# Scan operand rows padded to fill all 128 partitions: fourth zero part in the DRAM staging tensors, and removal of the on-chip zero fills

A Trainium2 kernel in raw Bass, reviewed for correctness before it was run.

## The reference

~~~python
import numpy as np
import jax
import jax.numpy as jnp
def _softmax(x, axis=-1):
    return jax.nn.softmax(x, axis=axis)
def _gelu(x):
    return jax.nn.gelu(x, approximate=True)
def _silu(x):
    return jax.nn.silu(x)
def _sigmoid(x):
    return jax.nn.sigmoid(x)
def _layernorm(x, axis=-1, eps=1e-05):
    m = jnp.mean(x, axis=axis, keepdims=True)
    v = jnp.var(x, axis=axis, keepdims=True)
    return (x - m) / jnp.sqrt(v + eps)
def _scatter_add(tgt, idx, src, axis=0):
    return tgt.at[idx].add(src)
def _segment_sum(src, seg, n):
    return jax.ops.segment_sum(src, seg, n)
kernel_name = 'mk_prb_d1_jaxref_r8_44defb'
def setup_inputs(seed: int=0):
    np.random.seed(seed)
    _w = jnp.asarray
    def _L0_attn_setup():
        import jax, jax.numpy as jnp
        import numpy as np
        DT_MIN, DT_MAX = (0.001, 0.1)
        EPS = 1e-05
        def rmsnorm(x, w):
            return x * jax.lax.rsqrt(jnp.mean(x * x, axis=-1, keepdims=True) + EPS) * w
        key = jax.random.key(seed)
        ks = jax.random.split(key, 12)
        B, T, D = (1, 256, 128)
        E, N, I, K = (2 * D, 64, 256, 4)
        s = lambda k, sh, fan: jax.random.normal(k, sh, jnp.float32) / np.sqrt(fan).astype(np.float32)
        return {'x': jax.random.normal(ks[0], (B, T, D), jnp.float32), 'input_norm_w': jnp.ones((D,), jnp.float32), 'ffn_norm_w': jnp.ones((D,), jnp.float32), 'in_proj_W': s(ks[1], (D, 2 * E), D), 'conv_W': s(ks[2], (K, 1, E), K), 'conv_b': jnp.zeros((E,), jnp.float32), 'dt_W': s(ks[3], (E, E), E), 'dt_b': jnp.zeros((E,), jnp.float32), 'B_W': s(ks[4], (E, N), E), 'C_W': s(ks[5], (E, N), E), 'A_log': -jnp.log(jnp.arange(1, N + 1, dtype=jnp.float32)), 'out_proj_W': s(ks[6], (E, D), E), 'gate_W': s(ks[7], (D, I), D), 'up_W': s(ks[8], (D, I), D), 'down_W': s(ks[9], (I, D), I)}
    _L0_attn_in = _L0_attn_setup()
    def _L0_ffn_setup():
        import jax, jax.numpy as jnp
        import numpy as np
        import math
        D_IN = 128
        FEATURES = (512, 512, 128)
        BATCH, SEQ = (8, 256)
        def _conn_dense(kernel_bool, x):
            w = jnp.where(kernel_bool, jnp.float32(1.0), jnp.float32(-1.0))
            return x @ w
        key = jax.random.key(seed)
        kx, kk0, kk1, kk2 = jax.random.split(key, 4)
        x = jax.random.normal(kx, (BATCH, SEQ, D_IN), dtype=jnp.float32)
        k0 = jax.random.randint(kk0, (2 * D_IN, FEATURES[0]), 0, 2).astype(jnp.bool_)
        k1 = jax.random.randint(kk1, (FEATURES[0], FEATURES[1]), 0, 2).astype(jnp.bool_)
        k2 = jax.random.randint(kk2, (FEATURES[1], FEATURES[2]), 0, 2).astype(jnp.bool_)
        s0 = jnp.asarray(1.0 / math.sqrt(2 * D_IN), dtype=jnp.float32)
        s1 = jnp.asarray(1.0 / math.sqrt(FEATURES[0]), dtype=jnp.float32)
        s2 = jnp.asarray(1.0 / math.sqrt(FEATURES[1]), dtype=jnp.float32)
        return {'x': x, 'k0': k0, 'k1': k1, 'k2': k2, 's0': s0, 's1': s1, 's2': s2}
    _L0_ffn_in = _L0_ffn_setup()
    _d = {'L0_attn_x': _L0_attn_in['x'], 'L0_attn_input_norm_w': _L0_attn_in['input_norm_w'], 'L0_attn_ffn_norm_w': _L0_attn_in['ffn_norm_w'], 'L0_attn_in_proj_W': _L0_attn_in['in_proj_W'], 'L0_attn_conv_W': _L0_attn_in['conv_W'], 'L0_attn_conv_b': _L0_attn_in['conv_b'], 'L0_attn_dt_W': _L0_attn_in['dt_W'], 'L0_attn_dt_b': _L0_attn_in['dt_b'], 'L0_attn_B_W': _L0_attn_in['B_W'], 'L0_attn_C_W': _L0_attn_in['C_W'], 'L0_attn_A_log': _L0_attn_in['A_log'], 'L0_attn_out_proj_W': _L0_attn_in['out_proj_W'], 'L0_attn_gate_W': _L0_attn_in['gate_W'], 'L0_attn_up_W': _L0_attn_in['up_W'], 'L0_attn_down_W': _L0_attn_in['down_W'], 'L0_ffn_k0': _L0_ffn_in['k0'], 'L0_ffn_k1': _L0_ffn_in['k1'], 'L0_ffn_k2': _L0_ffn_in['k2'], 'L0_ffn_s0': _L0_ffn_in['s0'], 'L0_ffn_s1': _L0_ffn_in['s1'], 'L0_ffn_s2': _L0_ffn_in['s2']}
    _x0 = _d['L0_attn_x']
    _d['L0_attn_x'] = jax.random.normal(jax.random.fold_in(jax.random.key(seed), 1), (8, 512, 128), dtype=_x0.dtype)
    del _x0
    return _d
def reference(L0_attn_x, L0_attn_input_norm_w, L0_attn_ffn_norm_w, L0_attn_in_proj_W, L0_attn_conv_W, L0_attn_conv_b, L0_attn_dt_W, L0_attn_dt_b, L0_attn_B_W, L0_attn_C_W, L0_attn_A_log, L0_attn_out_proj_W, L0_attn_gate_W, L0_attn_up_W, L0_attn_down_W, L0_ffn_k0, L0_ffn_k1, L0_ffn_k2, L0_ffn_s0, L0_ffn_s1, L0_ffn_s2):
    def _L0_attn_ref(x, input_norm_w, ffn_norm_w, in_proj_W, conv_W, conv_b, dt_W, dt_b, B_W, C_W, A_log, out_proj_W, gate_W, up_W, down_W):
        import jax, jax.numpy as jnp
        import numpy as np
        DT_MIN, DT_MAX = (0.001, 0.1)
        EPS = 1e-05
        def rmsnorm(x, w):
            return x * jax.lax.rsqrt(jnp.mean(x * x, axis=-1, keepdims=True) + EPS) * w
        Bsz, T, D = x.shape
        E = in_proj_W.shape[1] // 2
        N = A_log.shape[0]
        normed = rmsnorm(x, input_norm_w)
        xp = normed @ in_proj_W
        x_z, z = (xp[..., :E], xp[..., E:])
        xc = jax.lax.conv_general_dilated(x_z, conv_W, window_strides=(1,), padding='SAME', dimension_numbers=('NWC', 'WIO', 'NWC'), feature_group_count=E) + conv_b
        xc = jax.nn.silu(xc)
        dt = jnp.clip(jax.nn.softplus(xc @ dt_W + dt_b), DT_MIN, DT_MAX)
        Bp = xc @ B_W
        Cp = xc @ C_W
        A = -jnp.exp(A_log)
        def step(h, ins):
            x_t, dt_t, B_t, C_t = ins
            dA = jnp.exp(dt_t[..., None] * A)
            h = dA * h + dt_t[..., None] * B_t[:, None, :] * x_t[..., None]
            y_t = jnp.einsum('ben,bn->be', h, C_t)
            return (h, y_t)
        h0 = jnp.zeros((Bsz, E, N), x.dtype)
        _, y = jax.lax.scan(step, h0, (xc.transpose(1, 0, 2), dt.transpose(1, 0, 2), Bp.transpose(1, 0, 2), Cp.transpose(1, 0, 2)))
        y = y.transpose(1, 0, 2) * jax.nn.silu(z)
        x = x + y @ out_proj_W
        n2 = rmsnorm(x, ffn_norm_w)
        ffn = jax.nn.silu(n2 @ gate_W) * (n2 @ up_W) @ down_W
        return x + ffn
    def _L0_ffn_ref(x, k0, k1, k2, s0, s1, s2):
        import jax, jax.numpy as jnp
        import numpy as np
        import math
        D_IN = 128
        FEATURES = (512, 512, 128)
        BATCH, SEQ = (8, 256)
        def _conn_dense(kernel_bool, x):
            w = jnp.where(kernel_bool, jnp.float32(1.0), jnp.float32(-1.0))
            return x @ w
        h = jnp.concatenate([x, -x], axis=-1)
        h = s0 * _conn_dense(k0, h)
        h = jax.nn.relu(h) * 2
        h = s1 * _conn_dense(k1, h)
        h = jax.nn.relu(h) * 2
        h = s2 * _conn_dense(k2, h)
        return h
    x = L0_attn_x
    xn = _layernorm(x, axis=-1)
    x = x + _L0_attn_ref(xn, L0_attn_input_norm_w, L0_attn_ffn_norm_w, L0_attn_in_proj_W, L0_attn_conv_W, L0_attn_conv_b, L0_attn_dt_W, L0_attn_dt_b, L0_attn_B_W, L0_attn_C_W, L0_attn_A_log, L0_attn_out_proj_W, L0_attn_gate_W, L0_attn_up_W, L0_attn_down_W) + _L0_ffn_ref(xn, L0_ffn_k0, L0_ffn_k1, L0_ffn_k2, L0_ffn_s0, L0_ffn_s1, L0_ffn_s2)
    return x
_drawn_inputs = setup_inputs
def setup_inputs(seed=0):
    import zlib
    import numpy as np
    out = dict(_drawn_inputs(seed))
    spreads = {'L0_attn_input_norm_w': (1.0, 0.2),
     'L0_attn_ffn_norm_w': (1.0, 0.2),
     'L0_attn_conv_b': (0.0, 0.1),
     'L0_attn_dt_b': (0.0, 0.8)}
    factors = {'L0_attn_dt_W': 8.0}
    for name, (base, spread) in spreads.items():
        noise = np.random.default_rng([zlib.crc32(name.encode()), seed]).standard_normal(out[name].shape)
        drawn = base * np.exp(spread * noise) if base else spread * noise
        out[name] = jnp.asarray(drawn.astype(out[name].dtype))
    for name, factor in factors.items():
        out[name] = (out[name] * factor).astype(out[name].dtype)
    return out
~~~

## The kernel before

This version passed the check below.

Parts that the change does not touch are left out, as marked.

~~~python
from contextlib import ExitStack
import concourse.bass as bass
from concourse import mybir
F32 = mybir.dt.float32
BF16 = mybir.dt.bfloat16
U8 = mybir.dt.uint8
ALU = mybir.AluOpType
ACT = mybir.ActivationFunctionType
P = 128
EPS = 1e-5
DT_MIN, DT_MAX = 0.001, 0.1
def mamba_and_binary_mlp_block(nc: bass.Bass, x, norm_w, ffn_w, in_w, conv_w, conv_b, dt_w, dt_b, b_w, c_w,
                               a_log, out_w, gate_w, up_w, down_w, k0, k1, k2, s0, s1, s2, out):
    B, T, D = x.shape
    E = in_w.shape[1] // 2
    N = a_log.shape[0]
    I = gate_w.shape[1]
    H1, H2 = k0.shape[1], k1.shape[1]
    EH = E // P
    IH = I // P
    NJ = T // P
    NP = 3
    Q = B // 2
    TAPS = conv_w.shape[0]
    XB = B // 2
    PAD_L = (TAPS - 1) // 2
    TPAD = T + TAPS - 1
    assert D == P and 2 * N == P and T % P == 0
    TC = 16
    NC = T // TC
    HALF = B // 2
    HQ = Q // 2
    HROW = P // 2
    ROWS = NP * NP * HALF
    RSTEP = 3
    RFIRST = HROW + RSTEP - 1 - RSTEP * (ROWS // 2)
    assert RFIRST > 0 and HROW + HQ - 1 + RSTEP * (ROWS // 2) <= P
    QE = Q * E
    SELF = QE // 2
    RING = 4
    STEPS = 2 * TC
    LAG = 3
    TS = 2
    NDEC = 6
    NACC = 3
    BTS = STEPS // TS
    EARLY = 2
    CYCLE = 3
    assert CYCLE * BTS % NDEC == 0 and CYCLE * STEPS % NACC == 0
    TG = STEPS
    NG = T // TG
    BODIES = T // STEPS
    GT = TG // TC
    GTOK = GT * P
    u_stage = nc.dram_tensor("u_stage", (HQ, HQ, 2, NP, T, E), BF16, kind="Internal").ap()
    dt_stage = nc.dram_tensor("dt_stage", (2, T // TS, Q, TS, E), F32, kind="Internal").ap()
    b_stage = nc.dram_tensor("b_stage", (HQ, HQ, 2, NP, NP, T, 2 * N), BF16, kind="Internal").ap()
    with ExitStack() as ctx:
        def sb(name, shape, dt=F32):
            return ctx.enter_context(nc.sbuf_tensor(name, shape, dt))
        def sem(name):
            return ctx.enter_context(nc.semaphore(name))
        ps = ctx.enter_context(nc.psum_tensor("ps", [P, 8, 512], F32))
        ident = sb("ident", [P, P])
        zero_b = sb("zero_b", [P, E], BF16)
        mhalf = sb("mhalf", [P, NJ])
        w_out = sb("w_out", [P, EH, D])
        w_gate = sb("w_gate", [P, I])
        w_up = sb("w_up", [P, I])
# ... lines 70 to 77 left out
        cb_feat = sb("cb_feat", [P, 2, Q, T])
        b_rows = sb("b_rows", [P, 2, HQ, TC, P], BF16)
        c_cols = sb("c_cols", [P, 2, Q, TC * 2 * TC])
        moving = sb("moving", [P, 2, TC, E], BF16)
        k0_raw = sb("k0_raw", [P, 2, H1], U8)
        k1_raw = sb("k1_raw", [P, H1 // P, H2], U8)
        k2_raw = sb("k2_raw", [P, H2 // P, D], U8)
        wait_mark = sb("wait_mark", [P, 1])
        table_mark = sb("table_mark", [P, 1])
        inv_d = sb("inv_d", [P, NJ])
        eps_t = sb("eps_t", [P, NJ])
        parity = sb("parity", [P, 2])
        first_weights = sem("first_weights")
        weights = sem("weights")
        bin_loaded = sem("bin_loaded")
        chunk_loaded = [sem("chunk_loaded0"), sem("chunk_loaded1")]
        b_loaded = [sem("b_loaded0"), sem("b_loaded1")]
        rows_zeroed = sem("rows_zeroed")
        const_set = sem("const_set")
        const_zero = sem("const_zero")
        const_done = sem("const_done")
        taps_ready = sem("taps_ready")
        x_loaded = [sem(f"x_loaded{k}") for k in range(B // 2)]
        def settle(eng):
            eng.wait_ge(weights, NWEIGHTS)
        def wait_all(eng, waits):
            settle(eng)
            for s, v in waits:
                if not (isinstance(v, int) and v <= 0):
                    eng.wait_ge(s, v)
        c1 = ExitStack()
        x_tok = c1.enter_context(nc.sbuf_tensor("x_tok", [P, XB, NJ, D], F32))
        w_tap = c1.enter_context(nc.sbuf_tensor("w_tap", [P, TAPS, E], F32))
        w_dt = c1.enter_context(nc.sbuf_tensor("w_dt", [P, EH, E], F32))
        cb_raw = c1.enter_context(nc.sbuf_tensor("cb_raw", [P, EH, 2, N], F32))
        w_cb = c1.enter_context(nc.sbuf_tensor("w_cb", [P, EH, 2, P], F32))
        dtb_bc = c1.enter_context(nc.sbuf_tensor("dtb_bc", [P, E], F32))
        conv_bc = c1.enter_context(nc.sbuf_tensor("conv_bc", [P, TAPS, E], F32))
        stats = c1.enter_context(nc.sbuf_tensor("stats", [P, 2, NJ, 6], F32))
        mean_var = c1.enter_context(nc.sbuf_tensor("mean_var", [P, 2, NJ, 2], F32))
        nrm = c1.enter_context(nc.sbuf_tensor("nrm", [P, 6, NJ], F32))
        normed = c1.enter_context(nc.sbuf_tensor("normed", [P, 2, NJ, D], F32))
        xc_feat = c1.enter_context(nc.sbuf_tensor("xc_feat", [P, 2, EH, T], F32))
        soft = c1.enter_context(nc.sbuf_tensor("soft", [P, 3, NJ, E], F32))
        dt_tok = c1.enter_context(nc.sbuf_tensor("dt_tok", [P, 2, NJ, E], F32))
        u_tok = c1.enter_context(nc.sbuf_tensor("u_tok", [P, NJ, E], F32))
        u_rest = c1.enter_context(nc.sbuf_tensor("u_rest", [P, NJ, E], F32))
        b_tok = c1.enter_context(nc.sbuf_tensor("b_tok", [P, NJ, N], F32))
        b_rest = c1.enter_context(nc.sbuf_tensor("b_rest", [P, NJ, N], F32))
        u_parts = c1.enter_context(nc.sbuf_tensor("u_parts", [P, 2, NP, NJ, E], BF16))
        b_parts = c1.enter_context(nc.sbuf_tensor("b_parts", [P, 2, NP, NJ, 2 * N], BF16))
        w_in = c1.enter_context(nc.sbuf_tensor("w_in", [P, 2 * E], F32))
        n_feat = c1.enter_context(nc.sbuf_tensor("n_feat", [P, B, TPAD], F32))
        c1.close()
        first_loads = [
            (w_in[:], in_w),
            (conv_bc[:], conv_w.rearrange("k o e -> o k e").partition_broadcast(P).rearrange("p o k e -> p (o k) e")),
            (nw_col[:], norm_w.unsqueeze(1)),
        ] + [(cb_col[:, h:h + 1], conv_b[h * P:(h + 1) * P].unsqueeze(1)) for h in range(EH)]
        loads = [
            (w_dt[:], dt_w.rearrange("(h p) e -> p h e", p=P)),
# ... lines 139 to 141 left out
            (w_out[:], out_w.rearrange("(h p) d -> p h d", p=P)),
            (w_gate[:], gate_w), (w_up[:], up_w), (w_down[:], down_w.rearrange("(h p) d -> p h d", p=P)),
            (fw_col[:], ffn_w.unsqueeze(1)),
            (a_col[0:P:2, 0:1], a_log.unsqueeze(1)), (a_col[1:P:2, 0:1], a_log.unsqueeze(1)),
            (s_col[:, 0:1], s0.partition_broadcast(P)), (s_col[:, 1:2], s1.partition_broadcast(P)),
            (s_col[:, 2:3], s2.partition_broadcast(P)),
        ]
        NFIRST = 16 * len(first_loads)
        NWEIGHTS = 16 * len(loads)
        tokens_in = x.rearrange("b (p j) d -> p b (j d)", j=NJ)
        x_rows = x_tok[:].rearrange("p b j d -> p b (j d)")
        def product_rows(hq):
            first = RFIRST - 2 + hq
            return slice(first, first + RSTEP * (ROWS - 1) + 1, RSTEP)
        def load_u(sp, t, cb, hq):
            sp.dma_start(moving[product_rows(hq), cb].rearrange("r t e -> r (t e)"),
                         u_stage[hq, :, :, :, bass.ds(t, TC), :].rearrange("f b i t e -> (f b i) (t e)")
                         .unsqueeze(1).broadcast_to([HALF * NP, NP, TC * E])
                         ).then_inc(chunk_loaded[cb], 16)
        def load_b(sp, t, cb, hq):
            sp.dma_start(b_rows[product_rows(hq), cb, hq].rearrange("r t n -> r (t n)"),
                         b_stage[hq, :, :, :, :, bass.ds(t, TC), :].rearrange("f b i j t n -> (f b i j) (t n)")
                         ).then_inc(b_loaded[cb], 16)
        names = ("stats_ready moments_ready rms_ready normed_ready normed_t_ready n_feat_ready "
                 "xc_proj_ready z_proj_ready xc_ready z_ready tok_proj_ready xc_t_ready b_proj_ready c_proj_ready c_ready "
                 "v_ready exp_ready p_ready ln_ready log_err_ready dt0_ready dt_ready u_ready "
                 "b_copied u_split b_split parts_stored0 parts_stored1 dt_stored0 dt_stored1 pads_ready nrm_step "
                 "b_zeroed cb_placed u_hi_ready b_hi_ready u_r1_ready b_r1_ready u_mid_ready b_mid_ready w1_step")
        S = {n: sem(n) for n in names.split()}
        STORES = 2 + NP
        def batches(eng, slot, filling=None):
            def run(q, bb):
                def at(stage, d):
                    sq, sbb = q + (bb + d) // 2, (bb + d) % 2
                    if not isinstance(q, int) or 0 <= sq * 2 + sbb < B:
                        stage(sq, sbb)
                slot(at)
            for s in range(-1, B + 2):
                run(s // 2, s % 2)
                if s == 0 and filling is not None:
                    filling()
        def after(eng, name, n, per=1, back=0):
            if isinstance(n, int) and n - back < 0:
                return
            eng.wait_ge((G if name in G else S)[name], (n - back + 1) * per)
        NRM, BT, XC, DTT, CB, XCT = 0, 1, 2, 4, 6, 6
        ZB = (XC, NRM)
        c2 = ctx.enter_context(ExitStack())
        def pb(name, shape, dt=F32):
            return c2.enter_context(nc.sbuf_tensor(name, shape, dt))
# ... lines 192 to 196 left out
        w2 = pb("w2", [P, H2 // P, D])
        bin_step = sem("bin_step")
        bin_ready = sem("bin_ready")
        a_exp = sem("a_exp")
        a_ready = sem("a_ready")
        x_in = pb("x_in", [P, GT, D])
        y_tok = pb("y_tok", [P, GT, E])
# ... lines 204 to 224 left out
        G = {n: sem(n) for n in names.split()}
        K_STATS, K_MOMENTS, K_RSTD_SUM, K_RSTD, K_SHIFT, K_XN, K_XN_T, K_XN_FEAT = -7, -6, -5, -4, -2, 0, 2, 3
        K_Y_T, K_GATED, K_OUT, K_X1, K_SQUARE, K_RRMS_SUM, K_RRMS, K_BASE, K_N2 = 6, (7, 8), 9, 11, 12, 13, 15, 12, 17
        K_N2_T, K_N2_FEAT = 19, 20
        K_GATE, K_GATE_TANH, K_SILU, K_UP, K_HID = 22, 24, (25, 26), (30, 32), 33
        K_H1, K_H1_RELU = (7, 11), ((9, 10), (13,))
        K_H2, K_H2_RELU = (14, 24), ((22, 23), (32,))
        K_LAST, K_RESULT = 33, 38
# ... lines 233 to 240 left out
        def finish_last(finish):
            for k in range(STEPS):
                finish_groups(finish, BODIES, k)
            for k in range(STEPS, K_RESULT + 1):
                finish(NG - 1, k)
        def columns(ap, part, steps):
            n = ap.shape[-1] // len(steps)
            return ap[:, part * n:(part + 1) * n]
        def share(items, part, parts):
            return items[part * len(items) // parts:(part + 1) * len(items) // parts]
        start_zeroed = sem("start_zeroed")
        dt_loaded = [sem(f"dt_loaded{j}") for j in range(NDEC)]
        decay_ready = sem("decay_ready")
        self_decayed = [sem(f"self_decayed{p}") for p in range(Q // 2)]
        acc_decayed = sem("acc_decayed")
        self_input = sem("self_input")
        acc_state = sem("acc_state")
        self_state = [sem(f"self_state{p}") for p in range(Q // 2)]
        acc_copied = sem("acc_copied")
        contracted = sem("contracted")
        y_kept = sem("y_kept")
        c_placed = sem("c_placed")
        SELFP, FA, ACCP, YP, FB = 0, 2, 3, 6, 7
        LOADS = HQ
# ... lines 265 to 274 left out
        def acc_bank(m, k):
            return ACCP + (m * STEPS + k) % NACC
        def dec_slot(m, k):
            return (m * BTS + k // TS) % NDEC
        def dec_loads(m, r, k):
            return r * (CYCLE * BTS // NDEC) + (m * BTS + k // TS) // NDEC + 1
        def known(t):
            return isinstance(t, int)
        def wait_step(eng, s, t):
            if known(t) and t < 0:
                return
            eng.wait_ge(s, t + 1)
        with nc.Block() as block:
            @block.sync
            def _(sp):
                sp.dma_start(x_rows[:, 0:2], tokens_in[:, 0:2]).then_inc(x_loaded[0], 16)
                for dst, src in first_loads:
                    sp.dma_start(dst, src, allow_slow_non_contiguous=True).then_inc(first_weights, 16)
                for dst, src in loads:
                    sp.dma_start(dst, src, allow_slow_non_contiguous=True).then_inc(weights, 16)
                sp.dma_start(x_rows[:, 2:XB], tokens_in[:, 2:XB]).then_inc(x_loaded[1], 16)
                for dst, src in ((k0_raw, k0), (k1_raw, k1), (k2_raw, k2)):
                    sp.dma_start(dst[:], src.rearrange("(h p) f -> p h f", p=P)).then_inc(bin_loaded, 16)
                def load_dt(c, slot, waits):
                    wait_all(sp, waits)
                    for bb in range(2):
                        sp.dma_start(decay[bb:P:2, slot].rearrange("n q t e -> n (q t e)"),
                                     dt_stage[bb, bass.ds(c, 1)].rearrange("c q t e -> c (q t e)")
                                     .broadcast_to([N, Q * TS * E])
                                     ).then_inc(dt_loaded[slot], 16)
                def store(q, bb):
                    n = q * 2 + bb
                    wait_all(sp, [(S["dt_ready"], n + 1)])
                    sp.dma_start(dt_stage[bb, :, q].rearrange("(p c) s e -> p c (s e)", s=TS, p=P),
                                 dt_tok[:, bb].rearrange("p (c s) e -> p c (s e)", s=TS)
                                 ).then_inc(S[f"dt_stored{bb}"], 16)
                    for at, (parts, stage, i0, i1, ready) in enumerate(
                            [(u_parts, u_stage[q % HQ, q // HQ, bb], 0, 2, "u_mid_ready")]
                            + [(b_parts, b_stage[q % HQ, q // HQ, bb, i], 0, NP, "b_split") for i in range(NP)]
                            + [(u_parts, u_stage[q % HQ, q // HQ, bb], 2, 3, "u_split")]):
                        if n == B - 1 and at == 1:
                            sp.wait_ge(S["u_ready"], B)
                            sp.wait_ge(S["xc_t_ready"], B)
                            for e in range(2):
                                sp.wait_ge(S[f"dt_stored{e}"], Q * 16)
                            for c in range(EARLY):
                                load_dt(c, c, [])
                        wait_all(sp, [(S[ready], n + 1)])
                        sp.dma_start(stage[i0:i1].rearrange("i (p j) e -> p i (j e)", j=NJ),
                                     parts[:, bb, i0:i1].rearrange("p i j e -> p i (j e)")
                                     ).then_inc(S[f"parts_stored{bb}"], 16)
                for q in range(Q):
                    for bb in range(2):
                        n = q * 2 + bb
                        if n < B - XB and n % 2 == 0:
                            sp.wait_ge(S["normed_ready"], n + 2)
                            sp.dma_start(x_rows[:, n:n + 2], tokens_in[:, XB + n:XB + n + 2]
                                         ).then_inc(x_loaded[(XB + n) // 2], 16)
                        store(q, bb)
                sp.wait_ge(rows_zeroed, 2)
                for bb in range(2):
                    sp.wait_ge(S[f"parts_stored{bb}"], Q * (16 * STORES))
                for hq in range(HQ):
                    load_u(sp, 0, 0, hq)
                    load_b(sp, 0, 0, hq)
                for c in range(EARLY, NDEC):
                    load_dt(c, c, [])
                for hq in range(HQ):
                    load_u(sp, TC, 1, hq)
                    load_b(sp, TC, 1, hq)
                sp.wait_ge(S["z_ready"], B)
                def load_tokens(g):
# ... lines 347 to 356 left out
                def body(i, m, last=False):
                    t0 = i * STEPS
                    def next_dt(*done):
                        for k in done:
                            if not (last and k // TS + NDEC - 1 >= BTS):
                                load_dt(i * BTS + k // TS + NDEC - 1, (m * BTS + k // TS - 1) % NDEC,
                                        [(self_state[1], t0 + k)])
                    first = known(i) and i == 0
                    if not first:
                        wait_all(sp, [(acc_state, t0 + 1)])
                        load_u(sp, t0 + TC, 1, 0)
                        load_b(sp, t0 + TC, 1, 0)
                    next_dt(*range(TS, 5, TS))
                    if not first:
                        load_u(sp, t0 + TC, 1, 1)
                        load_b(sp, t0 + TC, 1, 1)
# ... lines 373 to 394 left out
                store(NG - 1)
                sp.wait_ge(G["f_stored"], 16 * GT * NG)
            @block.gpsimd
            def _(pool):
                nc.gpsimd.memset(ident[:], 0.0).then_inc(const_zero, 1)
                nc.gpsimd.memset(mhalf[:], -0.5)
                nc.gpsimd.memset(inv_d[:], 1.0 / D)
                nc.gpsimd.memset(eps_t[:], EPS).then_inc(const_set, 1)
                pool.wait_ge(const_zero, 1)
                nc.gpsimd.affine_select(out=ident[:], in_=ident[:], compare_op=ALU.not_equal, fill=1.0, base=0,
                                        pattern=[[-1, P]], channel_multiplier=1).then_inc(const_done, 1)
                nc.gpsimd.memset(zero_b[:], 0.0)
                nc.gpsimd.memset(n_feat[:, :, 0:PAD_L], 0.0)
                nc.gpsimd.memset(n_feat[:, :, PAD_L + T:TPAD], 0.0).then_inc(S["pads_ready"], 1)
                pool.wait_ge(const_set, 1)
                def norms(q, bb):
                    n = q * 2 + bb
                    after(pool, "moments_ready", n)
                    after(pool, "normed_ready", n, back=1)
                    var = mean_var[:, bb, :, 1]
                    steps = [
                        lambda: nc.gpsimd.tensor_tensor(nrm[:, 0], var, eps_t[:], ALU.add),
                        lambda: nc.gpsimd.tensor_tensor(nrm[:, 1], nrm[:, 0], mhalf[:], ALU.pow),
                        lambda: nc.gpsimd.tensor_tensor(nrm[:, 2], var, nrm[:, 1], ALU.mult),
                        lambda: nc.gpsimd.tensor_tensor(nrm[:, 3], nrm[:, 2], nrm[:, 1], ALU.mult),
                        lambda: nc.gpsimd.tensor_tensor(nrm[:, 3], nrm[:, 3], eps_t[:], ALU.add),
                        lambda: nc.gpsimd.tensor_tensor(nrm[:, 4], nrm[:, 3], mhalf[:], ALU.pow),
                    ]
                    for k, step in enumerate(steps):
                        step().then_inc(S["nrm_step"], 1)
                        pool.wait_ge(S["nrm_step"], n * len(steps) + k + 1)
                    nc.gpsimd.tensor_tensor(nrm[:, 5], nrm[:, 4], nrm[:, 1], ALU.mult).then_inc(S["rms_ready"], 1)
                def log_err(q, bb):
                    n = q * 2 + bb
                    if n == B - 1:
                        return
                    after(pool, "p_ready", n)
                    after(pool, "dt0_ready", n, back=1)
                    nc.gpsimd.tensor_tensor(soft[:, 2], soft[:, 2], soft[:, 1], ALU.subtract
                                            ).then_inc(S["log_err_ready"], 1)
                def first_rest(q, bb):
                    n = q * 2 + bb
                    if n == B - 1:
                        return
                    after(pool, "u_hi_ready", n)
                    after(pool, "u_split", n, back=1)
                    nc.gpsimd.tensor_tensor(u_rest[:], u_tok[:], u_parts[:, bb, 0], ALU.subtract
                                            ).then_inc(S["u_r1_ready"], 1)
                def second_rest(q, bb):
                    n = q * 2 + bb
                    if n == B - 1:
                        return
                    after(pool, "u_mid_ready", n)
                    nc.gpsimd.tensor_tensor(u_parts[:, bb, 2], u_rest[:], u_parts[:, bb, 1], ALU.subtract
                                            ).then_inc(S["u_split"], 1)
                def slot(at):
                    at(norms, 1)
                    at(first_rest, -2)
                    at(log_err, -1)
                    at(second_rest, -2)
                def prepare_scan():
                    nc.gpsimd.memset(b_parts[:], 0.0).then_inc(S["b_zeroed"], 1)
                    pool.wait_ge(weights, NWEIGHTS)
                    for bb in range(2):
                        for kind in range(2):
                            m = nc.gpsimd.tensor_copy(w_cb[:, :, bb, (bb + kind) % 2:P:2], cb_raw[:, :, kind])
                    m.then_inc(S["cb_placed"], 1)
                    nc.gpsimd.memset(moving[:, 0], 0.0)
                    nc.gpsimd.memset(b_rows[:, 0], 0.0).then_inc(rows_zeroed, 1)
                batches(pool, slot, prepare_scan)
                def decay_self(i, k, m):
                    t = i * STEPS + k
                    if k % 2 == 0:
                        pool.wait_ge(decay_ready, i * (STEPS // 2) + k // 2 + 1)
                    if known(t) and t == 0:
                        pool.wait_ge(start_zeroed, 1)
                    for p in range(HQ):
                        wait_step(pool, self_state[p], t - 1)
                        nc.gpsimd.tensor_tensor(decayed[:, p], decay[:, dec_slot(m, k), p, k % TS, :],
                                                state[:, (k - 1) % RING, p * E:(p + 1) * E], ALU.mult
                                                ).then_inc(self_decayed[p], 1)
                def finish(g, k):
                    if k == K_RSTD_SUM:
                        after(pool, "f_mv_ready", g)
                        after(pool, "f_xn_ready", g, back=1)
                        nc.gpsimd.tensor_tensor(f_nrm[:, 0], f_mv[:, :, 1], eps_t[:, 0:GT], ALU.add
                                                ).then_inc(G["f_rstd_sum"], 1)
                    if k == K_RSTD:
                        after(pool, "f_rstd_sum", g)
                        nc.gpsimd.tensor_tensor(f_nrm[:, 1], f_nrm[:, 0], mhalf[:, 0:GT], ALU.pow
                                                ).then_inc(G["f_rstd_ready"], 1)
                    if k == K_RRMS_SUM:
                        after(pool, "f_sumsq_ready", g)
                        after(pool, "f_n2_ready", g, back=1)
                        nc.gpsimd.tensor_tensor(f_nrm[:, 2], sumsq[:], inv_d[:, 0:GT], ALU.mult
                                                ).then_inc(G["f_mean_square"], 1)
                        after(pool, "f_mean_square", g)
                        nc.gpsimd.tensor_tensor(f_nrm[:, 2], f_nrm[:, 2], eps_t[:, 0:GT], ALU.add
                                                ).then_inc(G["f_rrms_sum"], 1)
                    if k == K_RRMS:
                        after(pool, "f_rrms_sum", g)
                        nc.gpsimd.tensor_tensor(f_nrm[:, 3], f_nrm[:, 2], mhalf[:, 0:GT], ALU.pow
                                                ).then_inc(G["f_rrms_ready"], 1)
                    if k == K_BASE:
                        after(pool, "f_x1_ready", g)
                        after(pool, "f_result", g, back=1)
                        nc.gpsimd.tensor_tensor(base[:], x_in[:], x1[:], ALU.add).then_inc(G["f_base"], 1)
                def step(i, k, m, r):
                    decay_self(i, k, m)
# ... lines 504 to 507 left out
            def _(pe):
# ... lines 509 to 551 left out
                def bc_products(q, bb):
# ... lines 553 to 560 left out
                    def transpose_xc(tokens):
                        for j in tokens:
                            for h in range(EH):
                                m = nc.tensor.transpose(
                                    ps[:, XCT + j // 2, (j % 2) * E + h * P:(j % 2) * E + (h + 1) * P],
                                    xc_feat[:, bb, h, j:T:NJ], ident[:])
                        return m
                    transpose_xc(range(NJ // 2, NJ))
                    after(pe, "b_copied", n, back=1)
# ... lines 570 to 593 left out
                def rows(f):
                    return slice(f * HROW, (f + 1) * HROW)
                def acc_matmul(m, k, p):
                    cb, kk = (k // TC) % 2, k % TC
                    return nc.tensor.matmul(ps[:, acc_bank(m, k), p * E:(p + 1) * E],
                                            b_rows[rows(1), cb, p, kk, :], moving[rows(1), cb, kk, :],
                                            start=False, stop=False, skip_group_check=True)
                def self_matmul(k, p):
                    cb, kk = (k // TC) % 2, k % TC
                    return nc.tensor.matmul(ps[:, SELFP + k % 2, p * E:(p + 1) * E], b_rows[rows(0), cb, p, kk, :],
                                            moving[rows(0), cb, kk, :], start=True, stop=True)
                def wait_chunk(i, k):
                    cb, kk = (k // TC) % 2, k % TC
                    if kk == 0:
                        pe.wait_ge(chunk_loaded[cb], (i + k // STEPS + 1) * (16 * LOADS))
                        pe.wait_ge(b_loaded[cb], (i + k // STEPS + 1) * (16 * HQ))
                def self_first():
                    wait_chunk(0, 0)
                    for p in range(HQ):
                        m = self_matmul(0, p)
                    m.then_inc(self_input, 1)
                def products(i, k, m):
# ... lines 616 to 620 left out
                    wait_step(pe, acc_decayed, t)
                    for p in range(HQ):
                        acc = acc_matmul(m, k, p)
                        if p == HQ - 1:
                            acc.then_inc(acc_state, 1)
                        if ahead:
                            own = self_matmul(k + 1, p)
                            if p == HQ - 1:
                                own.then_inc(self_input, 1)
                def contract(i, k):
                    t = i * STEPS + k
                    if known(t) and t < 0:
                        return
                    cb, kk = (k // TC) % 2, k % TC
                    if kk == 0:
# ... lines 636 to 744 left out
            def _(act):
# ... lines 746 to 784 left out
                def first_parts(q, bb):
# ... lines 786 to 788 left out
                    if not (isinstance(q, int) and q == 0):
                        act.wait_ge(S[f"parts_stored{bb}"], q * (16 * STORES))
                    for kind, tok, parts, ready in (("u", u_tok, u_parts, "u_ready"),
                                                    ("b", b_tok, b_parts, "b_copied")):
                        after(act, ready, n)
                        nc.scalar.copy(half(kind, parts, bb, 0), tok[:]).then_inc(S[kind + "_hi_ready"], 1)
                def half(kind, parts, bb, i):
                    return parts[:, bb, i, :, bb:P:2] if kind == "b" else parts[:, bb, i]
                def second_parts(q, bb):
                    n = q * 2 + bb
                    if isinstance(n, int) and n == B - 1:
                        silu_of_z(2)
                    for kind, rest, parts in (("u", u_rest, u_parts), ("b", b_rest, b_parts)):
                        after(act, kind + "_r1_ready", n)
                        nc.scalar.copy(half(kind, parts, bb, 1), rest[:]).then_inc(S[kind + "_mid_ready"], 1)
                def slot(at):
                    at(first_parts, -2)
                    at(normed_to_sbuf, 0)
                    at(c_to_sbuf, -1)
                    at(dt_exp, -1)
                    at(second_parts, -2)
                    at(dt_log, -1)
                    at(silus, 0)
                batches(act, slot)
                for z in range(3, B):
                    silu_of_z(z)
                act.wait_ge(rows_zeroed, 2)
                act.wait_ge(weights, NWEIGHTS)
                nc.scalar.activation(a_col[:, 1:2], a_col[:, 0:1], ACT.Exp).then_inc(a_exp, 1)
                act.wait_ge(a_exp, 1)
                nc.scalar.mul(a_col[:, 2:3], a_col[:, 1:2], -1.0).then_inc(a_ready, 1)
                act.wait_ge(a_ready, 1)
                def exp_decay(i, k, m, r):
                    t = i * STEPS + k
                    if known(t) and t >= T:
                        return
                    slot, ts = dec_slot(m, k), k % TS
                    if ts == 0:
                        act.wait_ge(dt_loaded[slot], dec_loads(m, r, k) * (16 * 2))
                    pair = decay[:, slot, :, ts:ts + 2, :].rearrange("p q t e -> p q (t e)")
                    nc.scalar.activation(pair, pair, ACT.Exp, scale=a_col[:, 2:3]).then_inc(decay_ready, 1)
                def place_c(chunk, cb):
                    for bb in range(2):
                        m = nc.scalar.mul(
                            c_cols[:, cb, :, bb * TC:bb * TC + (TC - 1) * (2 * TC + 1) + 1:2 * TC + 1],
                            cb_feat[:, bb, :, bass.ds(chunk * TC, TC)], parity[:, bb:bb + 1])
                    m.then_inc(c_placed, 1)
                def copy_state(i, k, m):
                    t = i * STEPS + k
                    if known(t) and t < 0:
                        return
                    act.wait_ge(acc_state, t + 2)
                    if not (known(t) and t == T - 1):
# ... lines 842 to 889 left out
            def _(dve):
# ... lines 891 to 906 left out
                def token_tile(n, j):
                    return x_tok[:, n % XB, j]
                def normalize(q, bb):
                    n = q * 2 + bb
# ... lines 911 to 916 left out
                def dt_bias(q, bb):
# ... lines 918 to 922 left out
                    nc.vector.tensor_tensor(soft[:, 0],
                                            ps[:, DTT:DTT + 2, :].rearrange("p a (c e) -> p (a c) e", c=2),
                                            dtb_bc[:].unsqueeze(1).broadcast_to([P, NJ, E]), ALU.add
                                            ).then_inc(S["v_ready"], 1)
                def b_to_sbuf(q, bb):
# ... lines 928 to 984 left out
                    at(moments, 1)
                    at(first_rests, -2)
                    at(dt_bias, -1)
                    at(normalize, 1)
                    at(b_to_sbuf, -1)
                    at(exp_to_p, -1)
                    at(second_rests, -2)
                    at(dt_and_u, -1)
                def prepare_scan():
                    dve.wait_ge(const_done, 1)
                    for bb in range(2):
                        nc.vector.tensor_reduce(parity[:, bb:bb + 1], ident[:, bb:P:2], mybir.AxisListType.X, ALU.add)
                    nc.vector.memset(c_cols[:], 0.0)
                    nc.vector.memset(moving[:, 1], 0.0)
                    nc.vector.memset(b_rows[:, 1], 0.0).then_inc(rows_zeroed, 1)
                batches(dve, slot, prepare_scan)
                dve.wait_ge(S["z_ready"], B)
                dve.wait_ge(S["u_split"], B)
                for bb in range(2):
                    dve.wait_ge(S[f"parts_stored{bb}"], Q * (16 * STORES))
                nc.vector.memset(state[:, RING - 1, 0:SELF], 0.0).then_inc(start_zeroed, 1)
                def step(i, k, m, r):
                    t = i * STEPS + k
                    if k % 2 == 0:
                        dve.wait_ge(decay_ready, i * (STEPS // 2) + k // 2 + 1)
                    dve.wait_ge(acc_state, t + 1)
                    wait_step(dve, acc_copied, t - NACC)
                    nc.vector.tensor_tensor(ps[:, acc_bank(m, k), :].rearrange("p (q e) -> p q e", q=HQ),
                                            decay[:, dec_slot(m, k), HQ:Q, k % TS, :],
                                            ps[:, acc_bank(m, k - 1), :].rearrange("p (q e) -> p q e", q=HQ), ALU.mult
                                            ).then_inc(acc_decayed, 1)
                    chunk = i * 2 + k // TC
# ... lines 1017 to 1140 left out
_INS = ["L0_attn_x", "L0_attn_input_norm_w", "L0_attn_ffn_norm_w", "L0_attn_in_proj_W", "L0_attn_conv_W",
# ... lines 1142 to 1144 left out
def kernel(**inputs):
# ... lines 1146 to 1151 left out
    for name in _INS:
# ... lines 1153 to 1156 left out
        args.append(nc.dram_tensor(f"in_{name}_dram", a.shape, _mybir.dt.from_np(a.dtype), kind="ExternalInput").ap())
    shape = tuple(inputs["L0_attn_x"].shape)
    args.append(nc.dram_tensor("out_0_dram", shape, _mybir.dt.from_np(_np.dtype("float32")), kind="ExternalOutput").ap())
    mamba_and_binary_mlp_block(nc, *args)
    r = _run(nc, [arrays], core_ids=[0])
    return r.results[0]["out_0_dram"]
~~~

## The change

The split-bf16 product rows of the scan are laid out densely. Each batch gets `NS = NP + 1` parts, so `NS * NS * HALF` rows for each of the two `hq` groups fill all 128 partitions with a stride of `HQ`. The fourth part is zero and is stored once into `u_stage` and `b_stage` from a small zeroed piece of `moving`, early on the sync queue. Because the padded rows now arrive with the chunk loads, the large memsets of `moving` and `b_rows` on GpSimd and VectorE are dropped, and the scan's first loads wait for the pad stores instead of `rows_zeroed`.

~~~diff
--- before.py
+++ after.py
@@ -30,12 +30,11 @@
     NC = T // TC
     HALF = B // 2
     HQ = Q // 2
     HROW = P // 2
-    ROWS = NP * NP * HALF
-    RSTEP = 3
-    RFIRST = HROW + RSTEP - 1 - RSTEP * (ROWS // 2)
-    assert RFIRST > 0 and HROW + HQ - 1 + RSTEP * (ROWS // 2) <= P
+    NS = NP + 1
+    ROWS = NS * NS * HALF
+    assert HQ * ROWS == P
     QE = Q * E
     SELF = QE // 2
     RING = 4
     STEPS = 2 * TC
@@ -51,11 +50,11 @@
     NG = T // TG
     BODIES = T // STEPS
     GT = TG // TC
     GTOK = GT * P
-    u_stage = nc.dram_tensor("u_stage", (HQ, HQ, 2, NP, T, E), BF16, kind="Internal").ap()
+    u_stage = nc.dram_tensor("u_stage", (HQ, HQ, 2, NS, T, E), BF16, kind="Internal").ap()
     dt_stage = nc.dram_tensor("dt_stage", (2, T // TS, Q, TS, E), F32, kind="Internal").ap()
-    b_stage = nc.dram_tensor("b_stage", (HQ, HQ, 2, NP, NP, T, 2 * N), BF16, kind="Internal").ap()
+    b_stage = nc.dram_tensor("b_stage", (HQ, HQ, 2, NS, NS, T, 2 * N), BF16, kind="Internal").ap()
     with ExitStack() as ctx:
         def sb(name, shape, dt=F32):
             return ctx.enter_context(nc.sbuf_tensor(name, shape, dt))
         def sem(name):
@@ -91,9 +90,11 @@
         weights = sem("weights")
         bin_loaded = sem("bin_loaded")
         chunk_loaded = [sem("chunk_loaded0"), sem("chunk_loaded1")]
         b_loaded = [sem("b_loaded0"), sem("b_loaded1")]
+        pad_zeroed = sem("pad_zeroed")
         rows_zeroed = sem("rows_zeroed")
+        pads_stored = sem("pads_stored")
         const_set = sem("const_set")
         const_zero = sem("const_zero")
         const_done = sem("const_done")
         taps_ready = sem("taps_ready")
@@ -150,14 +151,13 @@
         NWEIGHTS = 16 * len(loads)
         tokens_in = x.rearrange("b (p j) d -> p b (j d)", j=NJ)
         x_rows = x_tok[:].rearrange("p b j d -> p b (j d)")
         def product_rows(hq):
-            first = RFIRST - 2 + hq
-            return slice(first, first + RSTEP * (ROWS - 1) + 1, RSTEP)
+            return slice(hq, P, HQ)
         def load_u(sp, t, cb, hq):
             sp.dma_start(moving[product_rows(hq), cb].rearrange("r t e -> r (t e)"),
                          u_stage[hq, :, :, :, bass.ds(t, TC), :].rearrange("f b i t e -> (f b i) (t e)")
-                         .unsqueeze(1).broadcast_to([HALF * NP, NP, TC * E])
+                         .unsqueeze(1).broadcast_to([HALF * NS, NS, TC * E])
                          ).then_inc(chunk_loaded[cb], 16)
         def load_b(sp, t, cb, hq):
             sp.dma_start(b_rows[product_rows(hq), cb, hq].rearrange("r t n -> r (t n)"),
                          b_stage[hq, :, :, :, :, bass.ds(t, TC), :].rearrange("f b i j t n -> (f b i j) (t n)")
@@ -168,8 +168,9 @@
                  "b_copied u_split b_split parts_stored0 parts_stored1 dt_stored0 dt_stored1 pads_ready nrm_step "
                  "b_zeroed cb_placed u_hi_ready b_hi_ready u_r1_ready b_r1_ready u_mid_ready b_mid_ready w1_step")
         S = {n: sem(n) for n in names.split()}
         STORES = 2 + NP
+        PADS = 3 * B
         def batches(eng, slot, filling=None):
             def run(q, bb):
                 def at(stage, d):
                     sq, sbb = q + (bb + d) // 2, (bb + d) % 2
@@ -294,8 +295,18 @@
                     sp.dma_start(dst, src, allow_slow_non_contiguous=True).then_inc(weights, 16)
                 sp.dma_start(x_rows[:, 2:XB], tokens_in[:, 2:XB]).then_inc(x_loaded[1], 16)
                 for dst, src in ((k0_raw, k0), (k1_raw, k1), (k2_raw, k2)):
                     sp.dma_start(dst[:], src.rearrange("(h p) f -> p h f", p=P)).then_inc(bin_loaded, 16)
+                def store_pads(n):
+                    q, bb = n // 2, n % 2
+                    u_rows, b_planes = u_stage[q % HQ, q // HQ, bb], b_stage[q % HQ, q // HQ, bb]
+                    zeros = moving[:, 1, 0:2 * NS].rearrange("p t e -> p (t e)")
+                    sp.dma_start(u_rows[NP].rearrange("(p j) e -> p (j e)", j=NJ),
+                                 zeros[:, 0:NJ * E]).then_inc(pads_stored, 16)
+                    sp.dma_start(b_planes[NP].rearrange("k (p j) n -> p k (j n)", j=NJ),
+                                 zeros[:, 0:NS * NJ * 2 * N].rearrange("p (k n) -> p k n", k=NS)).then_inc(pads_stored, 16)
+                    sp.dma_start(b_planes[0:NP, NP].rearrange("k (p j) n -> p k (j n)", j=NJ),
+                                 zeros[:, 0:NP * NJ * 2 * N].rearrange("p (k n) -> p k n", k=NP)).then_inc(pads_stored, 16)
                 def load_dt(c, slot, waits):
                     wait_all(sp, waits)
                     for bb in range(2):
                         sp.dma_start(decay[bb:P:2, slot].rearrange("n q t e -> n (q t e)"),
@@ -322,17 +333,20 @@
                         wait_all(sp, [(S[ready], n + 1)])
                         sp.dma_start(stage[i0:i1].rearrange("i (p j) e -> p i (j e)", j=NJ),
                                      parts[:, bb, i0:i1].rearrange("p i j e -> p i (j e)")
                                      ).then_inc(S[f"parts_stored{bb}"], 16)
+                sp.wait_ge(pad_zeroed, 1)
+                for n in range(B):
+                    store_pads(n)
                 for q in range(Q):
                     for bb in range(2):
                         n = q * 2 + bb
                         if n < B - XB and n % 2 == 0:
                             sp.wait_ge(S["normed_ready"], n + 2)
                             sp.dma_start(x_rows[:, n:n + 2], tokens_in[:, XB + n:XB + n + 2]
                                          ).then_inc(x_loaded[(XB + n) // 2], 16)
                         store(q, bb)
-                sp.wait_ge(rows_zeroed, 2)
+                sp.wait_ge(pads_stored, 16 * PADS)
                 for bb in range(2):
                     sp.wait_ge(S[f"parts_stored{bb}"], Q * (16 * STORES))
                 for hq in range(HQ):
                     load_u(sp, 0, 0, hq)
@@ -403,8 +417,9 @@
                 pool.wait_ge(const_zero, 1)
                 nc.gpsimd.affine_select(out=ident[:], in_=ident[:], compare_op=ALU.not_equal, fill=1.0, base=0,
                                         pattern=[[-1, P]], channel_multiplier=1).then_inc(const_done, 1)
                 nc.gpsimd.memset(zero_b[:], 0.0)
+                nc.gpsimd.memset(moving[:, 1, 0:2 * NS], 0.0).then_inc(pad_zeroed, 1)
                 nc.gpsimd.memset(n_feat[:, :, 0:PAD_L], 0.0)
                 nc.gpsimd.memset(n_feat[:, :, PAD_L + T:TPAD], 0.0).then_inc(S["pads_ready"], 1)
                 pool.wait_ge(const_set, 1)
                 def norms(q, bb):
@@ -458,10 +473,8 @@
                     for bb in range(2):
                         for kind in range(2):
                             m = nc.gpsimd.tensor_copy(w_cb[:, :, bb, (bb + kind) % 2:P:2], cb_raw[:, :, kind])
                     m.then_inc(S["cb_placed"], 1)
-                    nc.gpsimd.memset(moving[:, 0], 0.0)
-                    nc.gpsimd.memset(b_rows[:, 0], 0.0).then_inc(rows_zeroed, 1)
                 batches(pool, slot, prepare_scan)
                 def decay_self(i, k, m):
                     t = i * STEPS + k
                     if k % 2 == 0:
@@ -811,9 +824,9 @@
                     at(silus, 0)
                 batches(act, slot)
                 for z in range(3, B):
                     silu_of_z(z)
-                act.wait_ge(rows_zeroed, 2)
+                act.wait_ge(rows_zeroed, 1)
                 act.wait_ge(weights, NWEIGHTS)
                 nc.scalar.activation(a_col[:, 1:2], a_col[:, 0:1], ACT.Exp).then_inc(a_exp, 1)
                 act.wait_ge(a_exp, 1)
                 nc.scalar.mul(a_col[:, 2:3], a_col[:, 1:2], -1.0).then_inc(a_ready, 1)
@@ -993,11 +1006,9 @@
                 def prepare_scan():
                     dve.wait_ge(const_done, 1)
                     for bb in range(2):
                         nc.vector.tensor_reduce(parity[:, bb:bb + 1], ident[:, bb:P:2], mybir.AxisListType.X, ALU.add)
-                    nc.vector.memset(c_cols[:], 0.0)
-                    nc.vector.memset(moving[:, 1], 0.0)
-                    nc.vector.memset(b_rows[:, 1], 0.0).then_inc(rows_zeroed, 1)
+                    nc.vector.memset(c_cols[:], 0.0).then_inc(rows_zeroed, 1)
                 batches(dve, slot, prepare_scan)
                 dve.wait_ge(S["z_ready"], B)
                 dve.wait_ge(S["u_split"], B)
                 for bb in range(2):
~~~

## The check

The check is the build for the chip, then a run in the instruction-level simulator with its race detector on. The run must end, and the outputs must be finite and agree with the reference within bounds. The ways it can end:

A. it passes
B. a data race: two accesses to the same memory (SBUF, PSUM or DRAM) that nothing orders, a PSUM bank conflict among them
C. a semaphore race: a wait that different increments can meet, or an increment or clear that is not ordered with a wait and can change what the wait sees
D. deadlock or hang: instructions wait on each other for ever, whether the build finds the cycle, the simulator stops, or the run times out
E. NaN or inf turns up in an output or on the way
F. wrong values: finite, but they differ from the reference by more than the check allows
G. a read of memory that was never written or still holds another tile's data, or an access out of bounds
H. the build refuses the kernel: no space, an operand or instruction that the hardware rules do not allow, or a check of the builder such as low-precision accumulation
I. the chip stops the program with an error

## The review, before the run

Sizes: B=8, T=512, E=256, N=64, NJ=4, Q=4, HQ=2, HALF=4, NS=4, ROWS=64.

**Row map.** `slice(hq, P, HQ)` gives 64 partitions of one parity. Rows run (f b i j), with 32 rows per f. So f=0 lands on partitions 0–63 and f=1 on 64–127, which matches `rows(f)`. This is safe.

**Pad content.** A product row (i, j) pairs u part i with b plane (i, j). `u_rows[NP]`, `b_planes[NP]` and `b_planes[0:NP, NP]` are zeroed. `store` fills `u_stage` parts 0–2 and b planes i<3, j<3. Every DRAM row that the loads read is therefore written.

**Pad shapes.** `moving[:, 1, 0:2 * NS]` holds 8·256 = 2048 elements. The stores need 1024, 4·512 = 2048 and 3·512 = 1536. These fit.

**Pad ordering.** The pool memset increments `pad_zeroed`, and SP waits for 1. There are 24 stores of 16 each, 384 in all, and SP waits for `16 * PADS` = 384. `load_u(sp, TC, 1, hq)` overwrites the zero source only after that wait. The first loads from the stages also come after it. No race is seen, and the early wait closes no cycle, because the pool memset depends only on constants.

**`rows_zeroed`.** There is now one increment, on the `c_cols` memset, which follows the `parity` reductions on VectorE. ScalarE waits for 1 before it reads `parity` or writes `c_cols`. No visible code still waits for 2.

**`moving` without its memset.** The two `load_u` calls for a chunk write both parities, so all 128 partitions of `moving[:, cb]` are written before PE reads them. Dropping this fill is safe.

**`b_rows` without its memset.** This is the place that deserves the least trust. The tensor is `[P, 2, HQ, TC, P]`, and its third index is the group. `load_b` writes `b_rows[product_rows(hq), cb, hq]`. Plane 0 receives only even partitions and plane 1 only odd ones.

PE reads every partition of a half: `b_rows[rows(0), cb, p, kk, :]` against `moving[rows(0), cb, kk, :]`. With p=0 the contraction covers partitions 0–63. The 32 even ones are group 0. The 32 odd ones pair group 1's u with plane 0 of `b_rows`. Those stationary entries must be zero, so that group 1 does not leak into group 0's columns.

In the old version `memset(b_rows[:, 0], 0.0)` on the pool and `memset(b_rows[:, 1], 0.0)` on VectorE supplied these zeros. They served as the mask between groups as well as the fill for unused rows. The change removes both. The DRAM padding adds zero rows within a group and never touches the opposite-parity partitions of a plane.

For each partition, one of the two group planes stays unwritten: 2·16·128 bf16, 8 KiB of its 16 KiB. `b_rows` comes from `sb` on the outer context, ahead of `c1`, so the later overlay of `c1` by `c2` puts no data under it. No visible line writes it other than `load_b`.

The simulator holds NaN there. The Trainium skill's page "TensorE: Matmul & The Clock Gate" gives the operation as `lhsT.T @ rhs`, so each output sums over all 64 rows. A NaN row poisons it whatever `moving` holds, a zero included. `self_first` hits this at step 0 for both p, and `acc_matmul` does the same on partitions 64–127. The NaN then enters the state and y, and reaches `out`. Semaphores do not help, because `b_loaded` counts complete normally.

The repair is to keep one zero fill of both buffers of `b_rows`, ordered before the first `load_b`.

**Other items.** The `load_u` broadcast is `[16, 4, 4096]` into 64 rows of 4096, so the element counts agree. The bf16 split itself is unchanged, and the extra rows would add only zeros.

The remaining doubt is the label: a non-finite value, or a read of never-written memory. Unwritten SBUF is filled with NaN rather than refused, so a non-finite value is the likelier first report.

Chances: A 3%, B 4%, C 1%, D 2%, E 60%, F 4%, G 24%, H 1%, I 1%.

Forecast: E

## The result

The version read memory that it had not written, or went out of bounds.

~~~text
RuntimeError: Attempt to read data for sbuf tensor b_rows (id: 21) accessed memory that's partially uninitialized
~~~

## The repair

A later version passed the same check. Against the failing version:

~~~diff
--- before.py
+++ after.py
@@ -339,18 +339,19 @@
                     store_pads(n)
                 for q in range(Q):
                     for bb in range(2):
                         n = q * 2 + bb
                         if n < B - XB and n % 2 == 0:
                             sp.wait_ge(S["normed_ready"], n + 2)
                             sp.dma_start(x_rows[:, n:n + 2], tokens_in[:, XB + n:XB + n + 2]
                                          ).then_inc(x_loaded[(XB + n) // 2], 16)
                         store(q, bb)
+                sp.wait_ge(rows_zeroed, 2)
                 sp.wait_ge(pads_stored, 16 * PADS)
                 for bb in range(2):
                     sp.wait_ge(S[f"parts_stored{bb}"], Q * (16 * STORES))
                 for hq in range(HQ):
                     load_u(sp, 0, 0, hq)
                     load_b(sp, 0, 0, hq)
                 for c in range(EARLY, NDEC):
                     load_dt(c, c, [])
                 for hq in range(HQ):
@@ -468,18 +469,19 @@
                     at(log_err, -1)
                     at(second_rest, -2)
                 def prepare_scan():
                     nc.gpsimd.memset(b_parts[:], 0.0).then_inc(S["b_zeroed"], 1)
                     pool.wait_ge(weights, NWEIGHTS)
                     for bb in range(2):
                         for kind in range(2):
                             m = nc.gpsimd.tensor_copy(w_cb[:, :, bb, (bb + kind) % 2:P:2], cb_raw[:, :, kind])
                     m.then_inc(S["cb_placed"], 1)
+                    nc.gpsimd.memset(b_rows[:, 0], 0.0).then_inc(rows_zeroed, 1)
                 batches(pool, slot, prepare_scan)
                 def decay_self(i, k, m):
                     t = i * STEPS + k
                     if k % 2 == 0:
                         pool.wait_ge(decay_ready, i * (STEPS // 2) + k // 2 + 1)
                     if known(t) and t == 0:
                         pool.wait_ge(start_zeroed, 1)
                     for p in range(HQ):
                         wait_step(pool, self_state[p], t - 1)
@@ -819,19 +821,19 @@
                     at(normed_to_sbuf, 0)
                     at(c_to_sbuf, -1)
                     at(dt_exp, -1)
                     at(second_parts, -2)
                     at(dt_log, -1)
                     at(silus, 0)
                 batches(act, slot)
                 for z in range(3, B):
                     silu_of_z(z)
-                act.wait_ge(rows_zeroed, 1)
+                act.wait_ge(rows_zeroed, 2)
                 act.wait_ge(weights, NWEIGHTS)
                 nc.scalar.activation(a_col[:, 1:2], a_col[:, 0:1], ACT.Exp).then_inc(a_exp, 1)
                 act.wait_ge(a_exp, 1)
                 nc.scalar.mul(a_col[:, 2:3], a_col[:, 1:2], -1.0).then_inc(a_ready, 1)
                 act.wait_ge(a_ready, 1)
                 def exp_decay(i, k, m, r):
                     t = i * STEPS + k
                     if known(t) and t >= T:
                         return
@@ -1001,19 +1003,20 @@
                     at(normalize, 1)
                     at(b_to_sbuf, -1)
                     at(exp_to_p, -1)
                     at(second_rests, -2)
                     at(dt_and_u, -1)
                 def prepare_scan():
                     dve.wait_ge(const_done, 1)
                     for bb in range(2):
                         nc.vector.tensor_reduce(parity[:, bb:bb + 1], ident[:, bb:P:2], mybir.AxisListType.X, ALU.add)
-                    nc.vector.memset(c_cols[:], 0.0).then_inc(rows_zeroed, 1)
+                    nc.vector.memset(c_cols[:], 0.0)
+                    nc.vector.memset(b_rows[:, 1], 0.0).then_inc(rows_zeroed, 1)
                 batches(dve, slot, prepare_scan)
                 dve.wait_ge(S["z_ready"], B)
                 dve.wait_ge(S["u_split"], B)
                 for bb in range(2):
                     dve.wait_ge(S[f"parts_stored{bb}"], Q * (16 * STORES))
                 nc.vector.memset(state[:, RING - 1, 0:SELF], 0.0).then_inc(start_zeroed, 1)
                 def step(i, k, m, r):
                     t = i * STEPS + k
                     if k % 2 == 0:
~~~

## Which parts matter

Each of these was run through the same check:

- the repair without its part at lines 348 to 348 (from `sp.wait_ge(pads_stored, 16 * PADS)`) of the failing version: passed the check
- the repair without its part at lines 828 to 828 (from `act.wait_ge(rows_zeroed, 1)`) of the failing version: passed the check
- only the part of the repair at lines 348 to 348 (from `sp.wait_ge(pads_stored, 16 * PADS)`) of the failing version: deadlocked ("DeadlockException: Deadlock detected! / simulate(): machine quiescent with 8 timeline(s) still parked — deadlock: /   core 0 I-1789: parked on SemWait { wait: SyncWait { sync_type: semaphore, id: 209, ant_name: Some("self_state0"), wait_mode: sem_ge_imm, wait_value: Some(1), wait_reg: None }, receive_overhead_ns: 35 }")
- the repair without its part at lines 477 to 477 (from `batches(pool, slot, prepare_scan)`) of the failing version: deadlocked ("DeadlockException: Deadlock detected! / simulate(): machine quiescent with 5 timeline(s) still parked — deadlock: /   core 0 I-1785: parked on SemWait { wait: SyncWait { sync_type: semaphore, id: 203, ant_name: Some("decay_ready"), wait_mode: sem_ge_imm, wait_value: Some(1), wait_reg: None }, receive_overhead_ns: 8 }")
- only the part of the repair at lines 477 to 477 (from `batches(pool, slot, prepare_scan)`) of the failing version: read memory that it had not written, or went out of bounds, as before
- only the part of the repair at lines 828 to 828 (from `act.wait_ge(rows_zeroed, 1)`) of the failing version: read memory that it had not written, or went out of bounds, as before

## Why

The fault is the removal of the two fills of `b_rows`: `nc.gpsimd.memset(b_rows[:, 0], 0.0).then_inc(rows_zeroed, 1)` on GpSimd and `nc.vector.memset(b_rows[:, 1], 0.0).then_inc(rows_zeroed, 1)` on VectorE. They did two jobs. They filled the partitions that no product row used, and they masked the two `hq` groups from each other. The fourth zero part takes over the first job only.

`b_rows` is `[P, 2, HQ, TC, P]`, with the group as its third index. `load_b` writes `b_rows[product_rows(hq), cb, hq]`, and `product_rows(hq)` is now `slice(hq, P, HQ)`. Plane 0 therefore receives partitions 0, 2, 4 and so on, and plane 1 receives 1, 3, 5 and so on. The zeros in `b_stage` travel through the same slice, so they never reach the opposite parity.

The reader takes every partition of a half. In `self_matmul` the stationary operand is `b_rows[rows(0), cb, p, kk, :]`, partitions 0 to 63. For p=0, 32 of them are loaded and 32 were never written. That is the message's "partially uninitialized".

The visible scan code reads this first in `self_first`, with k=0 and p=0, after `wait_chunk(0, 0)`. One partial run supports this. With only ScalarE's wait raised to 2, ScalarE never passes it and `decay_ready` never rises, yet the run still fails on an unwritten read, as before. Visible `acc_matmul` calls wait for `acc_decayed`, which needs `decay_ready`. PE lines left out could hold another early read.

The two memsets are the cure. Zero is the value the arithmetic needs there, because the matching `moving` rows carry the other group's u. One fill lasts the whole scan, since every later `load_b` rewrites only its own parity.

- The GpSimd memset alone fails as before. Buffer 1 is then still unfilled, and k=16 uses it.
- The repair without the GpSimd memset deadlocks on counts. VectorE gives the only increment, while SP and ScalarE wait for 2. ScalarE's wait stands before its first `exp_decay`, so `decay_ready` stays at 0, as the message shows.
- The repair without the VectorE part, and the two memsets with neither wait change, were not run.

The wait changes are not the cure. The repair passes without SP's `sp.wait_ge(rows_zeroed, 2)`, and it passes with ScalarE's wait left at 1. One path already orders the GpSimd fill before the loads: GpSimd's later `u_split` increments follow the fill, SP's stores wait for them, and the loads wait for `parts_stored`. VectorE's path lies partly in left-out lines.

SP's wait alone deadlocks, because only the `c_cols` memset increments `rows_zeroed`. SP stops before its first `load_u`, so PE gets no chunk. A waiter on `self_state0` at 1 fits GpSimd in `decay_self` at t=1, though the message does not name the engine.

The memsets of `moving` were not restored and the repair passes. The two `load_u` calls per chunk fill all 128 partitions of that chunk's buffer. The pad stores and `pads_stored` are not involved in the fault.

The evidence does not settle what orders the `c_cols` memset before ScalarE's use when its wait stays at 1. It also does not show which p the failing read had.

## On a chip

It can do harm. The Trainium skill's page "TensorE: Matmul & The Clock Gate" gives a matmul as `lhsT.T @ rhs`, so by the code's indexing one group's u times the leftover bytes of `b_rows` would be added into the other group's state. The results are wrong unless those products happen to vanish, as they do where the bytes are zero, and nothing shown says what they hold.

## The review in hindsight

The review named the cause and the repair but chose the neighbouring letter: E at 60%, G at 24%. The deciding step was right: "Plane 0 receives only even partitions and plane 1 only odd ones", set against a PE read of every partition of a half. It also saw that the old memsets "served as the mask between groups as well as the fill for unused rows".

The step that went wrong was "Unwritten SBUF is filled with NaN rather than refused". It assumed that the simulator lets a matmul read such bytes and reports only the NaN downstream. The run stopped at the read itself, naming `b_rows`. No line of the kernel decides between the two reports. What the code does show is that the first consumer is a direct read of a tensor half written, so a check on reads would fire before any value could spread.

Its finding that `moving` could lose its fill was right: the repair leaves that memset out and passes.

## What to carry to other kernels

Before a zero fill is removed because loads now cover the tensor, compare the full index set that is written with the full index set that is read, one plane at a time. Here the loads covered every partition of `moving` but only half the partitions of each `b_rows` plane. In a block-diagonal operand the zeros off the diagonal are data, and padding inside the blocks does not supply them. When such a fill also raises a semaphore, restore its increments and its wait values together, since SP's wait for 2 without the second increment deadlocked here.
